# Expert-weight staging moved into the attention buffers with two W1 slots, GELU written straight into the f32r operand, and conditional tail work in the expert phase

A Trainium2 kernel in raw Bass, reviewed for correctness before it was run.

## The reference

~~~python
import numpy as np
import jax
import jax.numpy as jnp
def _softmax(x, axis=-1):
    return jax.nn.softmax(x, axis=axis)
def _gelu(x):
    return jax.nn.gelu(x, approximate=True)
def _silu(x):
    return jax.nn.silu(x)
def _sigmoid(x):
    return jax.nn.sigmoid(x)
def _layernorm(x, axis=-1, eps=1e-05):
    m = jnp.mean(x, axis=axis, keepdims=True)
    v = jnp.var(x, axis=axis, keepdims=True)
    return (x - m) / jnp.sqrt(v + eps)
def _scatter_add(tgt, idx, src, axis=0):
    return tgt.at[idx].add(src)
def _segment_sum(src, seg, n):
    return jax.ops.segment_sum(src, seg, n)
kernel_name = 'mk_xattn_ffn_d1_seqx_r4_ed9e60'
def setup_inputs(seed: int=0):
    np.random.seed(seed)
    _w = jnp.asarray
    def _rec_inputs():
        import jax
        import jax.numpy as jnp
        _rk = jax.random.key(seed)
        x = 7.22e-05 + 1 * jax.random.normal(jax.random.fold_in(_rk, 1), (2, 1024, 256), jnp.float32)
        _lenS = 1024 - jax.random.randint(jax.random.fold_in(_rk, 7), (2,), 0, max(1, 1024 // 4) + 1, jnp.int32)
        _lenS2 = 154 - jax.random.randint(jax.random.fold_in(_rk, 8), (2,), 0, max(1, 154 // 4) + 1, jnp.int32)
        _ctx_1024P = jax.random.normal(jax.random.fold_in(_rk, 11), (2, 16, 256), jnp.float32)
        _ctx_1024c = jax.random.dirichlet(jax.random.fold_in(_rk, 511), 0.3 * jnp.ones((16,), jnp.float32), (2, 154))
        _ctx_1024t = jnp.einsum('bsk,bkd->bsd', _ctx_1024c, _ctx_1024P)
        _ctx_1024t = _ctx_1024t * jax.lax.rsqrt(jnp.mean(jnp.square(_ctx_1024t)) + 1e-12) * 0.953939
        ctx_1024 = 4.13588e-05 + 0.999923 * (_ctx_1024t + 0.3 * jax.random.normal(jax.random.fold_in(_rk, 611), (2, 154, 256), jnp.float32))
        return (x, ctx_1024)
    x, ctx_1024 = _rec_inputs()
    def _L0_xattn_setup():
        import jax, jax.numpy as jnp
        import numpy as np
        D_MODEL = 256
        NUM_HEADS = 16
        D_K = D_MODEL // NUM_HEADS
        key = jax.random.key(seed)
        ks = jax.random.split(key, 12)
        B, S = (4, 512)
        scale = 1.0 / np.sqrt(D_MODEL)
        inp = {'query': jax.random.normal(ks[0], (B, S, D_MODEL), jnp.float32), 'key': jax.random.normal(ks[1], (B, S, D_MODEL), jnp.float32), 'value': jax.random.normal(ks[2], (B, S, D_MODEL), jnp.float32), 'Wq': jax.random.normal(ks[3], (NUM_HEADS, D_MODEL, D_K), jnp.float32) * scale, 'bq': jax.random.normal(ks[4], (NUM_HEADS, D_K), jnp.float32) * 0.01, 'Wk': jax.random.normal(ks[5], (NUM_HEADS, D_MODEL, D_K), jnp.float32) * scale, 'bk': jax.random.normal(ks[6], (NUM_HEADS, D_K), jnp.float32) * 0.01, 'Wv': jax.random.normal(ks[7], (NUM_HEADS, D_MODEL, D_K), jnp.float32) * scale, 'bv': jax.random.normal(ks[8], (NUM_HEADS, D_K), jnp.float32) * 0.01, 'Wo': jax.random.normal(ks[9], (NUM_HEADS * D_K, D_MODEL), jnp.float32) * scale, 'bo': jax.random.normal(ks[10], (D_MODEL,), jnp.float32) * 0.01}
        return inp
    _L0_xattn_all = _L0_xattn_setup()
    _L0_xattn_in = {k: v for k, v in _L0_xattn_all.items() if k in ('Wq', 'bq', 'Wk', 'bk', 'Wv', 'bv', 'Wo', 'bo')}
    del _L0_xattn_all
    def _L0_ffn_setup():
        import jax, jax.numpy as jnp
        import numpy as np
        B, S, D, E, K = (4, 512, 256, 8, 2)
        H = 4 * D
        key = jax.random.key(seed)
        k0, k1, k2, k3 = jax.random.split(key, 4)
        x = jax.random.normal(k0, (B, S, D), dtype=jnp.float32)
        router_w = jax.random.normal(k1, (E, D), dtype=jnp.float32) * 0.02
        w1 = jax.random.normal(k2, (E, H, D), dtype=jnp.float32) * 0.02
        w2 = jax.random.normal(k3, (E, D, H), dtype=jnp.float32) * 0.02
        return {'x': x, 'router_w': router_w, 'w1': w1, 'w2': w2}
    _L0_ffn_all = _L0_ffn_setup()
    _L0_ffn_in = {k: v for k, v in _L0_ffn_all.items() if k in ('router_w', 'w1', 'w2')}
    del _L0_ffn_all
    return {'x': x, 'ctx_1024': ctx_1024, 'L0_xattn_Wq': _L0_xattn_in['Wq'], 'L0_xattn_bq': _L0_xattn_in['bq'], 'L0_xattn_Wk': _L0_xattn_in['Wk'], 'L0_xattn_bk': _L0_xattn_in['bk'], 'L0_xattn_Wv': _L0_xattn_in['Wv'], 'L0_xattn_bv': _L0_xattn_in['bv'], 'L0_xattn_Wo': _L0_xattn_in['Wo'], 'L0_xattn_bo': _L0_xattn_in['bo'], 'L0_ffn_router_w': _L0_ffn_in['router_w'], 'L0_ffn_w1': _L0_ffn_in['w1'], 'L0_ffn_w2': _L0_ffn_in['w2']}
def reference(x, ctx_1024, L0_xattn_Wq, L0_xattn_bq, L0_xattn_Wk, L0_xattn_bk, L0_xattn_Wv, L0_xattn_bv, L0_xattn_Wo, L0_xattn_bo, L0_ffn_router_w, L0_ffn_w1, L0_ffn_w2):
    import jax
    import jax.numpy as jnp
    def _L0_xattn_ref(query, key, value, Wq, bq, Wk, bk, Wv, bv, Wo, bo):
        import jax, jax.numpy as jnp
        import numpy as np
        D_MODEL = 256
        NUM_HEADS = 16
        D_K = D_MODEL // NUM_HEADS
        q = jnp.einsum('bsd,hdk->bhsk', query, Wq) + bq[None, :, None, :]
        k = jnp.einsum('bsd,hdk->bhsk', key, Wk) + bk[None, :, None, :]
        v = jnp.einsum('bsd,hdk->bhsk', value, Wv) + bv[None, :, None, :]
        scores = jnp.einsum('bhqk,bhsk->bhqs', q, k) / jnp.sqrt(jnp.asarray(D_K, q.dtype))
        attn = jax.nn.softmax(scores, axis=-1)
        heads = jnp.einsum('bhqs,bhsk->bhqk', attn, v)
        B, H, S, K = heads.shape
        concat = jnp.transpose(heads, (0, 2, 1, 3)).reshape(B, S, H * K)
        return concat @ Wo + bo
    def _L0_ffn_ref(x, router_w, w1, w2):
        import jax, jax.numpy as jnp
        import numpy as np
        B, S, D, E, K = (4, 512, 256, 8, 2)
        H = 4 * D
        b, s, d = x.shape
        e = router_w.shape[0]
        logits = jnp.einsum('bsd,ed->bse', x, router_w)
        probs = jax.nn.softmax(logits, axis=-1)
        topk_vals, topk_idx = jax.lax.top_k(probs, K)
        x_flat = x.reshape(b * s, d)
        vals = topk_vals.reshape(b * s, K)
        idx = topk_idx.reshape(b * s, K)
        out = jnp.zeros_like(x_flat)
        for eid in range(e):
            w = jnp.sum(jnp.where(idx == eid, vals, jnp.zeros((), x.dtype)), axis=-1)
            h = jax.nn.gelu(x_flat @ w1[eid].T, approximate=False)
            y = h @ w2[eid].T
            out = out + w[:, None] * y
        return out.reshape(b, s, d)
    x = x + _L0_xattn_ref(_layernorm(x, axis=-1), ctx_1024, ctx_1024, L0_xattn_Wq, L0_xattn_bq, L0_xattn_Wk, L0_xattn_bk, L0_xattn_Wv, L0_xattn_bv, L0_xattn_Wo, L0_xattn_bo)
    x = x + _L0_ffn_ref(_layernorm(x, axis=-1), L0_ffn_router_w, L0_ffn_w1, L0_ffn_w2)
    return x
_drawn_inputs = setup_inputs
def setup_inputs(seed=0):
    import zlib
    import numpy as np
    out = dict(_drawn_inputs(seed))
    spreads = {}
    factors = {'L0_xattn_bq': 29.946, 'L0_xattn_bk': 64.0, 'L0_xattn_bv': 6.735, 'L0_xattn_bo': 6.146}
    for name, (base, spread) in spreads.items():
        noise = np.random.default_rng([zlib.crc32(name.encode()), seed]).standard_normal(out[name].shape)
        drawn = base * np.exp(spread * noise) if base else spread * noise
        out[name] = jnp.asarray(drawn.astype(out[name].dtype))
    for name, factor in factors.items():
        out[name] = (out[name] * factor).astype(out[name].dtype)
    return out
~~~

## The kernel before

This version passed the check below.

Parts that the change does not touch are left out, as marked.

~~~python
import numpy as np
import concourse.bass as bass
from concourse import mybir
from contextlib import ExitStack, nullcontext
B, S, D = 2, 1024, 256
KEYS = 154
HEADS, DK = 16, 16
E, HID = 8, 1024
TOK = B * S
P = 128
TILES = TOK // P
KC = D // P
REM = KEYS - P
GH = P // DK
GROUPS = HEADS // GH
QUADS = HEADS // 4
PAIR = 2 * P
PAIRS = (2 * TOK + E * (PAIR - 1)) // PAIR
SLOTS = 2 * PAIRS
ROW = D + 2
PICKS = 2 * TILES
HJ = HID // P
W1, W2 = KC * HID, HJ * D
WB = W1 + W2
VW = HEADS * 32 + QUADS * 64
EPS = 1e-5
def xattn_moe_kernel(nc, x, ctxT, wq, bq, wk, bk, wv, bv, wo, bo, rwT, wexp,
# ... lines 28 to 30 left out
    ALU, ACT, AX = mybir.AluOpType, mybir.ActivationFunctionType, mybir.AxisListType
    rows = nc.dram_tensor("rows", [TOK + P, ROW], fp32).ap()
    with ExitStack() as ctx:
        def sb(name, shape, dt=fp32):
            return ctx.enter_context(nc.sbuf_tensor(name, shape, dt))
        def sem(name):
            return ctx.enter_context(nc.semaphore(name))
# ... lines 38 to 53 left out
        bo_sb = sb("bo_sb", [P, D])
        half_sb = sb("half_sb", [P, 1])
        XS = sb("XS", [P, TILES * D])
        xs = XS[:, :].rearrange("p (t d) -> p t d", t=TILES)
        LG = sb("LG", [P, TILES, E])
        KBN = B * GROUPS * GH * KEYS
        HT = 2 * HJ * PAIR
        KB = sb("KB", [P, 2 * W1 + 4 * W2 + HT], f32r)
        ws1 = KB[:, 0:2 * W1].rearrange("p (s w) -> p s w", s=2)
        ws2 = KB[:, 2 * W1:2 * W1 + 4 * W2].rearrange("p (e s w) -> p e s w", e=2, s=2)
        kb_hi = KB[:, 0:KBN].rearrange("p (b g j k) -> p b g j k", b=B, g=GROUPS, j=GH)
        kb_lo = KB[:, KBN:2 * KBN].rearrange("p (b g j k) -> p b g j k", b=B, g=GROUPS, j=GH)
        V_all = sb("V_all", [P, B, VW])
        V_cur = sb("V_cur", [P, 2, VW])
        big = sb("big", [P, 2 * (HEADS * KEYS + HEADS * P)])
        DSZ = HEADS * KEYS
        diff = [big[:, u * DSZ:(u + 1) * DSZ].rearrange("p (h k) -> p h k", h=HEADS) for u in range(2)]
        o1 = 2 * DSZ
        pm = [big[:, o1 + u * HEADS * P:o1 + (u + 1) * HEADS * P].rearrange("p (h k) -> p h k", h=HEADS)
              for u in range(2)]
        o2 = o1 + 2 * HEADS * P
        ctx_sb = big[:, 0:KC * B * KEYS].rearrange("p (c n) -> p c n", c=KC)
        wk_sb = big[:, 1024:1024 + KC * D].rearrange("p (c n) -> p c n", c=KC)
        wv_sb = big[:, 2048:2048 + KC * D].rearrange("p (c n) -> p c n", c=KC)
        KT = big[:, 3072:3072 + GROUPS * B * KEYS].rearrange("p (g n) -> p g n", g=GROUPS)
        o3 = 2 * KBN
        KTr = KB[:, o3:o3 + 2 * GROUPS * B * KEYS].rearrange("p (s g n) -> p s g n", s=2, g=GROUPS)
        wraw1, wraw2 = big[:, 0:W1], big[:, W1:WB]
        pr = sb("pr", [P, 2, HEADS, 32])
        PT = sb("PT", [P, 5, 4, P])
        half = sb("half", [P, 4, 64])
        fold = sb("fold", [P, 2, HEADS, 32])
        st1 = sb("st1", [P, 2, 6])
        mv1 = sb("mv1", [P, 2, 4])
        xn = sb("xn", [P, 2, D])
        xnT = sb("xnT", [P, 2, KC, P])
        qf = sb("qf", [P, 2, GROUPS, P])
        o4 = o3 + 2 * GROUPS * B * KEYS
        q_hi = KB[:, o4:o4 + 2 * D].rearrange("p (u g n) -> p u g n", u=2, g=GROUPS)
        q_lo = KB[:, o4 + 2 * D:o4 + 4 * D].rearrange("p (u g n) -> p u g n", u=2, g=GROUPS)
        mx = sb("mx", [P, 2, 4])
        den = sb("den", [P, HEADS])
# ... lines 96 to 98 left out
        OT = sb("OT", [P, 2, GROUPS, P])
# ... lines 100 to 145 left out
        XG = big[:, WB:WB + 4 * ROW].rearrange("p (u c) -> p u c", u=4)
# ... lines 147 to 158 left out
        ps_s = [ctx.enter_context(nc.psum_tensor(f"ps_s{u}", [P, 2, 512], fp32)) for u in range(2)]
        ps_t = [ctx.enter_context(nc.psum_tensor(f"ps_t{u}", [P, 512], fp32)) for u in range(2)]
        ps_a = ctx.enter_context(nc.psum_tensor("ps_a", [P, 512], fp32))
        ps_c = ctx.enter_context(nc.psum_tensor("ps_c", [P, 512], fp32))
# ... lines 163 to 177 left out
        half_made, fold_made, den_made, rec_made, rden_made = (sem(n) for n in
            ("half_made", "fold_made", "den_made", "rec_made", "rden_made"))
        pv_psum, rT_psum, rT_made, OT_made = (sem(n) for n in ("pv_psum", "rT_psum", "rT_made", "OT_made"))
        xb_made, wo_psum, x1_made = sem("xb_made"), sem("wo_psum"), sem("x1_made")
        vcur_made = [sem(f"vcur_made{u}") for u in range(2)]
        x1_stored = [sem(f"x1_stored{u}") for u in range(2)]
        xr_stored = [sem(f"xr_stored{u}") for u in range(2)]
        st2_made, mv2_made, var2_made, rstd2_made, xn2_made = (sem(n) for n in ("st2_made", "mv2_made", "var2_made", "rstd2_made", "xn2_made"))
        xn2T_psum, xn2T_made, lg_psum, lg_made = (sem(n) for n in ("xn2T_psum", "xn2T_made", "lg_psum", "lg_made"))
        r_step, r_shift, r_exp, pick_made, rank_psum = (sem(n) for n in ("r_step", "r_shift", "r_exp", "pick_made", "rank_psum"))
        at_slot_made, at_lane_made, coded_made, codes_psum = (sem(n) for n in
            ("at_slot_made", "at_lane_made", "coded_made", "codes_psum"))
        lane_made, code_made, pairs_made = sem("lane_made"), sem("code_made"), sem("pairs_made")
        w1_loaded, w1_hi, w1_lo = sem("w1_loaded"), sem("w1_hi"), sem("w1_lo")
        w2_loaded, w2_hi, w2_lo = sem("w2_loaded"), sem("w2_hi"), sem("w2_lo")
        xg_loaded = [sem(f"xg_loaded{u}") for u in range(2)]
        xgT_psum, xgT_made, gtok_made, wr1, wrow_made = (sem(n) for n in
            ("xgT_psum", "xgT_made", "gtok_made", "wr1", "wrow_made"))
        up_psum, hid_made, hidT_hi, hidT_lo, xgT_hi = (sem(n) for n in
            ("up_psum", "hid_made", "hidT_hi", "hidT_lo", "xgT_hi"))
        down_psum, low_made, ys_made, added = sem("down_psum"), sem("low_made"), sem("ys_made"), sem("added")
        dve_passed, pool_passed = sem("dve_passed"), sem("pool_passed")
        block = ctx.enter_context(nc.Block())
        LOOP0, LOOP1 = 4, TILES - 2
        def steps(eng, step):
            for t in range(LOOP0):
                step(t, t % 2, t // 2, lambda d, t=t: 0 <= t + d < TILES)
            with eng.Fori(LOOP0 // 2, LOOP1 // 2) as i:
                for u in range(2):
                    step(2 * i + u, u, i, lambda d: True)
            for t in range(LOOP1, TILES + 2):
                step(t, t % 2, t // 2, lambda d, t=t: 0 <= t + d < TILES)
        PARTS1 = [slice(k * HID + h * (HID // 2), k * HID + (h + 1) * (HID // 2)) for h in range(2) for k in range(KC)]
        NP1 = len(PARTS1)
        FF_LOOP = 2 * TOK // PAIR
        def ff_pairs(eng, pair):
            for s in range(4):
                pair(s, s, 0, lambda d: True)
            with eng.Fori(1, FF_LOOP // 4) as i:
                for u in range(4):
                    pair(4 * i + u, u, i, lambda d: True)
            def remaining(s):
                with if_used(eng, s):
                    pair(s, s % 4, s // 4, lambda d: s + d < PAIRS)
                    if s + 1 < PAIRS:
# ... lines 223 to 225 left out
        def block_keys(eng, b, g, made, parts=(0, 1)):
            for part in parts:
                kb = (kb_hi, kb_lo)[part]
                src = KTr[:, part, g, b * KEYS:(b + 1) * KEYS].bitcast(fp32)
                eng.tensor_tensor(kb[:, b, g, :, :], src.unsqueeze(1).to_broadcast([P, GH, KEYS]),
                                  mask_sb[:, :].unsqueeze(2).to_broadcast([P, GH, KEYS]), ALU.mult).then_inc(made, 1)
        def table(t, s):
            return t[0:1, s:s + 1] if isinstance(s, int) else t[0:1, bass.ds(s, 1)]
        def if_used(eng, s):
            if not isinstance(s, int) or s < FF_LOOP:
                return nullcontext()
# ... lines 237 to 241 left out
        def _(sp):
            sp.dma_start(ctx_sb, ctxT.rearrange("(c p) n -> p c n", p=P)).then_inc(ld_k, 16)
            sp.dma_start(wk_sb, wk.rearrange("(c p) n -> p c n", p=P)).then_inc(ld_k, 16)
            sp.dma_start(bk_sb[:, :], bk.rearrange("(g p) -> p g", p=P),
                         allow_slow_non_contiguous=True).then_inc(ld_k, 16)
            sp.dma_start(mask_sb[:, :], headmask).then_inc(ld_k, 16)
            sp.dma_start(wv_sb, wv.rearrange("(c p) n -> p c n", p=P)).then_inc(ld_v, 16)
# ... lines 249 to 258 left out
            def step(t, u, i, has):
                if isinstance(t, int) and t == LOOP0 - 1:
                    sp.wait_ge(v_made, B * 6)
                if has(0):
                    if not isinstance(t, int) or t >= 2:
                        sp.wait_ge(pv_psum, t - 1)
                    src = V_all[:, t // (TILES // B), :] if isinstance(t, int) else \
                        V_all[:, bass.ds(t // (TILES // B), 1), :].squeeze(1)
                    sp.dma_start(V_cur[:, u, :], src).then_inc(vcur_made[u], 16)
                if has(-2):
                    sp.wait_ge(x1_made, t - 1)
                    sp.dma_start(out[bass.ds((t - 2) * P, P), :], x1[:, u, :]).then_inc(x1_stored[u], 16)
                    sp.wait_ge(xn2_made, t - 1)
                    sp.dma_start(rows[bass.ds((t - 2) * P, P), 0:D], xn2[:, u, :]).then_inc(xr_stored[u], 16)
            steps(sp, step)
            sp.wait_ge(t_psum, 5 * TILES)
            sp.wait_ge(fold_made, 5 * TILES)
            for e in range(E):
                if e == 1:
                    sp.wait_ge(wts_made, 1)
                    sp.dma_start(rows[0:TOK, D:D + 2].rearrange("(t p) c -> p t c", p=P), wts[:, :, :],
                                 allow_slow_non_contiguous=True).then_inc(wts_stored, 16)
                    for u in range(2):
                        sp.wait_ge(xg_loaded[u], 32)
                if e:
                    sp.wait_ge(w1_lo, NP1 * e)
                sp.dma_start(wraw1, wexp[e, :, 0:W1]).then_inc(w1_loaded, 16)
                if e:
                    sp.wait_ge(w2_lo, e)
                sp.dma_start(wraw2, wexp[e, :, W1:WB]).then_inc(w2_loaded, 16)
        @block.gpsimd
        def _(pool):
            pool.memset(ones_bf[:, :], 1.0).then_inc(const_made, 1)
            pool.memset(half_sb[:, :], -0.5).then_inc(const_made, 1)
            pool.memset(zero[:, :], 0.0).then_inc(zero_made, 1)
            pool.memset(V_all[:, :, :], 0.0).then_inc(v_zeroed, 1)
            pool.memset(pr[:, :, :, :], 0.0).then_inc(p_zeroed, 1)
            pool.wait_ge(const_made, 2)
            def wait_alone(s, n):
                pool.wait_ge(s, n)
                if not isinstance(n, int):
                    pool.sem_inc(pool_passed, 1)
            def rstd(t, u, stats, made, rstd_made):
                pool.wait_ge(made, t + 1)
                pool.tensor_tensor(stats[:, u, 3:4], stats[:, u, 2:3], half_sb[:, :], ALU.pow).then_inc(rstd_made, 1)
            def xs_tile(t):
                return xs[:, bass.ds(t, 1), :].squeeze(1) if not isinstance(t, int) else xs[:, t, :]
            def split_q(t, u):
                pool.wait_ge(q_hi_made, t + 1)
                if not isinstance(t, int) or t >= 2:
                    wait_alone(s_psum, 4 * (t - 1))
                pool.tensor_tensor(q_lo[:, u, :, :], qf[:, u, :, :], q_hi[:, u, :, :].bitcast(fp32),
                                   ALU.subtract).then_inc(q_split, 1)
            def fold_quad(t, u, q):
                pool.wait_ge(p_made, 4 * t + q + 1)
# ... lines 314 to 364 left out
            for k in range(2):
                picks = slice(k * TILES, (k + 1) * TILES)
                pool.tensor_scalar(pick_code[:, picks], tilecode_sb[:, picks], float(P) * (1 - 2 * k),
                                   lane_1[:, k:k + 1], ALU.mult, ALU.add).then_inc(code_made, 1)
            def gather(u, h):
                n = 2 * (u % 2) + h
                pool.indirect_dma_start(XG[:, n, :], None, rows,
                                        bass.IndirectOffsetOnAxis(gtok[:, n:n + 1], 0)).then_inc(xg_loaded[u % 2], 16)
            pool.wait_ge(zero_stored, 32)
            for u in range(2):
# ... lines 375 to 377 left out
            for u in range(2):
                for h in range(2):
                    gather(u, h)
            for u in range(2):
                pool.wait_ge(x1_stored[u], 16 * TILES // 2)
            def left_by(s):
                wait_alone(gtok_made, s + 2)
                wait_alone(xgT_made, s + 1)
                wait_alone(wrow_made, s + 1)
            left_by(0)
            for h in range(2):
                gather(2, h)
            def pair(s, u, i, has):
                if has(3):
                    left_by(s + 1)
                for h in range(2):
                    if has(3):
                        gather((u + 3) % 4, h)
                    wait_alone(ys_made, 2 * s + h + 1)
                    if h or not isinstance(s, int) or s >= 1:
                        wait_alone(added, 32 * s + 16 * h)
                    pool.indirect_dma_start(out, bass.IndirectOffsetOnAxis(rowtok[:, u, h:h + 1], 0),
                                            ys[:, 2 * (u % 2) + h, :], None, compute_op=ALU.add).then_inc(added, 16)
                if isinstance(s, int) and s >= FF_LOOP:
                    pool.wait_ge(added, 32 * (s + 1))
            pool.wait_ge(pairs_made, 1)
            read_used(pool)
            ff_pairs(pool, pair)
            pool.wait_ge(added, 32 * FF_LOOP)
        @block.scalar
        def _(act):
            def to_cols(v, ap):
                return act.dma_start(ap, v.rearrange("(g p) -> p g", p=P), allow_slow_non_contiguous=True)
            xv = x.rearrange("(t p) d -> p t d", p=P)
            act.dma_start(xs[:, 0:1, :], xv[:, 0:1, :]).then_inc(ld_xa, 16)
# ... lines 413 to 424 left out
            def evac_xnT(t, u):
# ... lines 426 to 428 left out
                act.activation(xnT[:, u, :, :], ps_a[:, 0:KC * P].rearrange("p (c n) -> p c n", c=KC),
                               ACT.Copy).then_inc(xnT_made, 1)
            def evac_q(t, u):
                act.wait_ge(q_psum, t + 1)
# ... lines 433 to 440 left out
                act.wait_ge(qf_made, t + 1)
                act.activation(q_hi[:, u, :, :], qf[:, u, :, :], ACT.Copy).then_inc(q_hi_made, 1)
            evac_xnT(0, 0)
            evac_q(0, 0)
# ... lines 445 to 460 left out
            def evac_t(t, k, u):
                act.wait_ge(t_psum, 5 * t + k + 1)
                if not isinstance(t, int) or t >= 1:
                    act.wait_ge(pv_psum, t)
                act.activation(PT[:, k, :, :], ps_t[(5 * u + k) % 2][:, :].rearrange("p (a n) -> p a n", a=4),
                               ACT.Copy).then_inc(t_made, 1)
            def step(t, u, i, has):
                v = 1 - u
# ... lines 469 to 482 left out
                if has(-2):
# ... lines 484 to 486 left out
                    act.activation(xn2T[:, :, :], ps_c[:, 0:KC * P].rearrange("p (c n) -> p c n", c=KC),
                                   ACT.Copy).then_inc(xn2T_made, 1)
                if has(0):
                    exp(t, u, 2)
                if has(-1):
# ... lines 492 to 494 left out
                    act.activation(rT[:, :, :], ps_a[:, D:2 * D].rearrange("p (g n) -> p g n", g=GROUPS),
                                   ACT.Copy).then_inc(rT_made, 1)
                if has(0):
                    evac_t(t, 0, u)
                    evac_t(t, 1, u)
                    exp(t, u, 3)
                    act.activation(pr[:, u, :, 0:REM], diff[u][:, :, P:KEYS], ACT.Exp).then_inc(pr_made, 1)
            steps(act, step)
            act.wait_ge(r_shift, 1)
            act.activation(r_ex[:, :, :], r_a[:, :, :], ACT.Exp).then_inc(r_exp, 1)
            act.wait_ge(r_shift, 2)
            act.activation(r_e2[:, :], r_s[:, :], ACT.Exp).then_inc(r_exp, 1)
            def split_w1(e):
                act.wait_ge(w1_loaded, 16 * e + 16)
                for cols in PARTS1:
                    act.activation(ws1[:, 0, cols], wraw1[:, cols], ACT.Copy).then_inc(w1_hi, 1)
            def split_w2(e, par):
                act.wait_ge(w2_loaded, 16 * e + 16)
                dst = ws2[:, par, 0, :] if isinstance(par, int) else ws2[:, bass.ds(par, 1), 0, :].squeeze(1)
                act.activation(dst, wraw2, ACT.Copy).then_inc(w2_hi, 1)
            split_w1(0)
            def gelu(s):
                for b in range(4):
                    act.wait_ge(up_psum, 4 * s + b + 1)
                    if not isinstance(s, int) or s >= 1:
                        act.wait_ge(hidT_lo, 4 * s + b - 3)
                    act.activation(hid[:, b, :], ps_s[b // 2][:, b % 2, :], ACT.Gelu).then_inc(hid_made, 1)
            def scale_low(s, u, h):
                act.wait_ge(down_psum, 2 * s + h + 1)
                act.wait_ge(wrow_made, s + 1)
                if not isinstance(s, int) or s >= 1:
                    act.wait_ge(ys_made, 2 * s + h - 1)
                act.activation(y_low[:, h, :], ps_t[h][:, D:2 * D], ACT.Copy,
                               scale=wrow[:, u, h, 3:4]).then_inc(low_made, 1)
            act.wait_ge(wts_made, 1)
            act.activation(r_e2[:, 0:1], lane_sb[:, :], ACT.Gelu)
            split_w2(0, 0)
            act.wait_ge(pairs_made, 1)
            read_used(act)
            to_split = act.value_load(table(t_split, 0), min_val=0, max_val=E * E - 1)
            gelu(0)
            with act.If(to_split > 0):
                split_w1(to_split % E)
            def pair(s, u, i, has):
                if has(1):
                    to_split = act.value_load(table(t_split, s + 1), min_val=0, max_val=E * E - 1)
                    with act.If(to_split >= E):
                        e = to_split // E
                        split_w2(e, e % 2)
                    with if_used(act, s + 1):
                        gelu(s + 1)
                    with act.If(to_split % E > 0):
                        split_w1(to_split % E)
                for h in range(2):
                    scale_low(s, u, h)
            ff_pairs(act, pair)
        @block.vector
        def _(dve):
            def wait_alone(s, n):
                dve.wait_ge(s, n)
                if not isinstance(n, int):
                    dve.sem_inc(dve_passed, 1)
            def x_tile(t):
                return xs[:, t, :] if isinstance(t, int) else xs[:, bass.ds(t, 1), :].squeeze(1)
            def sums1(t, u):
                if not isinstance(t, int) or t >= 2:
# ... lines 561 to 568 left out
            def norm1(t, u):
# ... lines 570 to 572 left out
                dve.tensor_scalar(xn[:, u, :], x_tile(t), mv1[:, u, 0:1], mv1[:, u, 3:4],
                                  ALU.subtract, ALU.mult).then_inc(xn_made, 1)
            def norm2(t, u, i):
                dve.wait_ge(rstd2_made, t + 1)
# ... lines 577 to 579 left out
                dve.tensor_scalar(xn2[:, u, :], x1[:, u, :], mv2[:, u, 0:1], mv2[:, u, 3:4],
                                  ALU.subtract, ALU.mult).then_inc(xn2_made, 1)
            def start1(t, loaded):
                dve.wait_ge(loaded, 16)
# ... lines 584 to 590 left out
            for g in range(GROUPS):
# ... lines 592 to 596 left out
                dve.tensor_tensor(KTr[:, 1, g, :], KT[:, g, :], KTr[:, 0, g, :].bitcast(fp32),
                                  ALU.subtract).then_inc(kt_lo, 1)
            block_keys(dve, 0, 0, kb_made, (0,))
            start1(1, ld_xb)
# ... lines 601 to 621 left out
            def maxima(t, q):
                dve.wait_ge(s_psum, 4 * t + q + 1)
                src, m = split_heads(q)
                dve.tensor_reduce(m, src, AX.X, ALU.max).then_inc(mx_made, 1)
            def shift(t, u, q):
                dve.wait_ge(mx_made, 4 * t + q + 1)
# ... lines 628 to 631 left out
                dve.tensor_tensor(dst, src, m.unsqueeze(3).to_broadcast([P, 2, 2, KEYS]),
                                  ALU.subtract).then_inc(diff_made, 1)
            def step(t, u, i, has):
                v = 1 - u
# ... lines 636 to 716 left out
            then(dve.tensor_copy(before_bf[:, :], before_sb[:, :]))
            def top(src, m, o):
                then(dve.tensor_reduce(m, src, AX.X, ALU.max))
                then(dve.tensor_tensor(r_b[:, :, :], src, bc_t(m), ALU.is_ge))
# ... lines 721 to 737 left out
            top(LG[:, :, :], r_m1[:, :], r_o1[:, :, :])
            dve.tensor_tensor(r_a[:, :, :], LG[:, :, :], bc_t(r_m1[:, :]), ALU.subtract).then_inc(r_shift, 1)
            then(dve.scalar_tensor_tensor(r_rank[:, 0:TILES, :], r_o1[:, :, :], -3e38, LG[:, :, :], ALU.mult, ALU.add))
            top(r_rank[:, 0:TILES, :], r_m2[:, :], r_o2[:, :, :])
            dve.tensor_tensor(r_s[:, :], r_m2[:, :], r_m1[:, :], ALU.subtract).then_inc(r_shift, 1)
            then(dve.memset(r_pick[:, TILES, :], 0.0))
            dve.tensor_tensor(r_pick[:, 0:TILES, :], r_o1[:, :, :], r_o2[:, :, :], ALU.add).then_inc(pick_made, 1)
# ... lines 745 to 755 left out
            for n, d in enumerate((1, 2, 4)):
                then(dve.tensor_tensor(r_p[:, 1 - n % 2, 4:4 + E], r_p[:, n % 2, 4:4 + E],
                                       r_p[:, n % 2, 4 - d:4 + E - d], ALU.add))
            then(dve.tensor_tensor(r_st[:, :], r_p[:, 1, 4:4 + E], r_n[:, :], ALU.subtract))
            then(dve.tensor_scalar(r_base[:, :], r_st[:, :], float(PAIR), None, ALU.mult))
            then(dve.tensor_tensor(r_a[:, :, :], r_rank[:, 0:TILES, :], bc_e(r_base[:, :]), ALU.add))
# ... lines 762 to 775 left out
            then(dve.scalar_tensor_tensor(lane_f[:, :], slot_f[:, :], -float(P),
                                          r_pos[:, :, :].rearrange("p k t -> p (k t)"), ALU.mult, ALU.add))
            for k in range(4):
                picks = slice(8 * k, 8 * k + 8)
                dve.tensor_tensor(at_lane[:, picks, :], count_sb[:, :].unsqueeze(1).to_broadcast([P, 8, P]),
                                  lane_f[:, picks].unsqueeze(2).to_broadcast([P, 8, P]),
                                  ALU.is_equal).then_inc(at_lane_made, 1)
            first_tables()
            dve.tensor_copy(t_used[:, :], r_p[0:1, 1, 3 + E:4 + E]).then_inc(pairs_made, 1)
            def split_w1(e):
                for n, cols in enumerate(PARTS1):
                    dve.wait_ge(w1_hi, NP1 * e + n + 1)
                    dve.tensor_tensor(ws1[:, 1, cols], wraw1[:, cols], ws1[:, 0, cols].bitcast(fp32),
                                      ALU.subtract).then_inc(w1_lo, 1)
            def split_w2(e, par):
                dve.wait_ge(w2_hi, e + 1)
                hi, lo = (ws2[:, par, k, :] if isinstance(par, int) else ws2[:, bass.ds(par, 1), k, :].squeeze(1)
                          for k in range(2))
                dve.tensor_tensor(lo, wraw2, hi.bitcast(fp32), ALU.subtract).then_inc(w2_lo, 1)
            dve.wait_ge(codes_psum, 1)
            code = ps_a[:, 0:SLOTS]
            then(dve.tensor_scalar(t_a[:, :], code, -1.0, None, ALU.mult))
            then(dve.tensor_tensor(t_a[:, :], code, t_a[:, :], ALU.max))
            then(dve.tensor_scalar(t_b[:, :], code, 0.0, lane_1[:, 0:1], ALU.is_equal, ALU.mult))
            dve.scalar_tensor_tensor(gtok[:, :], t_a[:, 0:4], -1.0, t_b[:, 0:4], ALU.add, ALU.add).then_inc(gtok_made, 1)
# ... lines 801 to 804 left out
            def columns(a, s):
                return a[:, 2 * s:2 * s + 2] if isinstance(s, int) else a[:, bass.ds(2 * s, 2)]
            def take_rows(s, u, more):
                dve.wait_ge(xgT_psum, s + 1)
                if not isinstance(s, int) or s >= 2:
                    dve.wait_ge(up_psum, 4 * (s - 1))
                turned = ps_c[:, :].rearrange("p (c n) -> p c n", c=KC)
                dve.tensor_copy(xgT[:, u % 2, 0, :, :], turned).then_inc(xgT_hi, 1)
                n = 2 * (u % 2)
                if more:
                    dve.tensor_copy(gtok[:, n:n + 2], columns(tok_i, s + 2)).then_inc(gtok_made, 1)
                dve.wait_ge(xgT_hi, s + 1)
                dve.tensor_tensor(xgT[:, u % 2, 1, :, :], turned, xgT[:, u % 2, 0, :, :].bitcast(fp32),
                                  ALU.subtract).then_inc(xgT_made, 1)
                if not isinstance(s, int) or s >= 4:
                    dve.wait_ge(added, 32 * (s - 3))
                dve.tensor_tensor(wrow[:, u, :, 0:2], XG[:, n:n + 2, D:D + 2],
                                  t_k[:, 2 * s:2 * s + 2, :] if isinstance(s, int) else t_k[:, bass.ds(2 * s, 2), :],
                                  ALU.mult).then_inc(wr1, 1)
                dve.tensor_copy(rowtok[:, u, :], columns(tok_i, s))
                dve.wait_ge(wr1, s + 1)
                dve.tensor_tensor(wrow[:, u, :, 3], wrow[:, u, :, 0], wrow[:, u, :, 1], ALU.add).then_inc(wrow_made, 1)
            def turn(s, u):
                if not isinstance(s, int) or s >= 2:
                    dve.wait_ge(down_psum, 2 * (s - 1))
                for b in range(4):
                    js = slice(2 * b, 2 * b + 2)
                    src = hid[:, b, :].rearrange("p (j n) -> p j n", j=2)
                    dve.wait_ge(hid_made, 4 * s + b + 1)
                    dve.tensor_copy(hidT[u % 2][:, 0, js, :], src).then_inc(hidT_hi, 1)
                    dve.wait_ge(hidT_hi, 4 * s + b + 1)
                    dve.tensor_tensor(hidT[u % 2][:, 1, js, :], src, hidT[u % 2][:, 0, js, :].bitcast(fp32),
                                      ALU.subtract).then_inc(hidT_lo, 1)
            take_rows(0, 0, True)
            take_rows(1, 1, True)
            split_w2(0, 0)
            read_used(dve)
            to_split = dve.value_load(table(t_split, 0), min_val=0, max_val=E * E - 1)
            turn(0, 0)
            with dve.If(to_split > 0):
                split_w1(to_split % E)
            def pair(s, u, i, has):
                if has(1):
                    to_split = dve.value_load(table(t_split, s + 1), min_val=0, max_val=E * E - 1)
                    with dve.If(to_split >= E):
                        e = to_split // E
                        split_w2(e, e % 2)
                    with if_used(dve, s + 1):
                        turn(s + 1, (u + 1) % 4)
                    with dve.If(to_split % E > 0):
                        split_w1(to_split % E)
                if has(2):
                    take_rows(s + 2, (u + 2) % 4, has(4))
                for h in range(2):
                    dve.wait_ge(low_made, 2 * s + h + 1)
                    if not isinstance(s, int) or s >= 2:
                        dve.wait_ge(added, 32 * (s - 2) + 16 * (h + 1))
                    dve.scalar_tensor_tensor(ys[:, 2 * (u % 2) + h, :], ps_t[h][:, 0:D], wrow[:, u, h, 3:4],
                                             y_low[:, h, :], ALU.mult, ALU.add).then_inc(ys_made, 1)
            ff_pairs(dve, pair)
        @block.tensor
        def _(pe):
            mm = pe.matmul
            def keep_busy(n):
                for _ in range(n):
                    mm(ps_t[0][:, :].rearrange("p (a n) -> p a n", a=4), ones_bf[:, :],
                       ones_bf[:, :].unsqueeze(1).to_broadcast([P, 4, P]), start=True, stop=True)
            pe.wait_ge(const_made, 2)
            keep_busy(12)
# ... lines 874 to 888 left out
            for g in range(GROUPS):
                for c in range(KC):
                    last = mm(ps_s[0][:, g, 0:B * KEYS], wk_sb[:, c, g * P:(g + 1) * P], ctx_sb[:, c, :],
                              start=c == 0, stop=c == KC - 1)
            last.then_inc(k_psum, 1)
# ... lines 894 to 940 left out
            def pv(t, u, i):
# ... lines 942 to 945 left out
                for g in range(GROUPS):
# ... lines 947 to 951 left out
                    for a in range(2):
                        for r in range(4):
                            h = g * GH + 2 * r + a
                            last = mm(ps_a[32 * r:32 * r + 32, cols], V_cur[:, u, 32 * h:32 * h + 32],
                                      PT[:, h // 4, h % 4, :], start=False, stop=True, skip_group_check=True)
                last.then_inc(pv_psum, 1)
            def rec_transposes(t):
                pe.wait_ge(rden_made, t + 1)
# ... lines 960 to 1039 left out
            last.then_inc(codes_psum, 1)
            def row_transposes(s, u):
                pe.wait_ge(xg_loaded[u % 2], 32 * (s // 2) + 32)
                if not isinstance(s, int) or s >= 1:
# ... lines 1044 to 1051 left out
            PARTS = ((0, 0), (1, 0), (0, 1))
            def up(s, u, e):
                pe.wait_ge(xgT_made, s + 1)
                for j in range(HJ):
                    if j % 4 == 0:
                        pe.wait_ge(w1_lo, NP1 * e + 2 * (j // 4) + 2)
                    if j % 2 == 0 and (not isinstance(s, int) or s >= 1):
                        pe.wait_ge(hid_made, 4 * s + j // 2 - 3)
                    for k in range(KC):
                        for n, (a, w) in enumerate(PARTS):
                            last = mm(ps_s[j // 4][:, j // 2 % 2, (j % 2) * PAIR:(j % 2 + 1) * PAIR],
                                      w1[:, w, k, j * P:(j + 1) * P], xgT[:, u % 2, a, k, :],
                                      start=k == 0 and n == 0, stop=k == KC - 1 and n == 2)
                    if j % 2:
                        last.then_inc(up_psum, 1)
            def down(s, u, e):
                par = e % 2
                pe.wait_ge(w2_lo, e + 1)
                for h in range(2):
# ... lines 1071 to 1073 left out
                    for j in range(HJ):
                        if h == 0 and j % 2 == 0:
                            pe.wait_ge(hidT_lo, 4 * s + j // 2 + 1)
                        mm(ps_t[h][:, :].rearrange("p (w d) -> p w d", w=2), hidT[u % 2][:, 0, j, half_rows],
                           w2[:, bass.ds(par, 1), :, j, :].squeeze(1), start=j == 0, stop=j == HJ - 1,
                           skip_group_check=True)
                        last = mm(ps_t[h][:, 0:D], hidT[u % 2][:, 1, j, half_rows],
                                  w2[:, bass.ds(par, 1), 0, j, :].squeeze(1), start=False, stop=j == HJ - 1,
                                  skip_group_check=True)
                    last.then_inc(down_psum, 1)
            keep_busy(20)
            row_transposes(0, 0)
            pe.wait_ge(pairs_made, 1)
            read_used(pe)
            up(0, 0, 0)
            row_transposes(1, 1)
            def pair(s, u, i, has):
                both = pe.value_load(table(t_pair, s), min_val=0, max_val=E * E - 1)
                e0, e1 = both % E, both // E
                if has(1):
                    with if_used(pe, s + 1):
                        up(s + 1, (u + 1) % 4, e1)
                if has(2):
                    row_transposes(s + 2, (u + 2) % 4)
                down(s, u, e0)
            ff_pairs(pe, pair)
def kernel(x, ctx_1024, L0_xattn_Wq, L0_xattn_bq, L0_xattn_Wk, L0_xattn_bk, L0_xattn_Wv, L0_xattn_bv,
           L0_xattn_Wo, L0_xattn_bo, L0_ffn_router_w, L0_ffn_w1, L0_ffn_w2):
    import concourse.bacc as _bacc
    from concourse.bass_utils import run_bass_kernel_spmd as _run
    def laid(a, *order):
        return np.ascontiguousarray(np.asarray(a).transpose(*order)) if order else np.asarray(a)
    w1 = laid(L0_ffn_w1, 0, 2, 1).reshape(E, KC, P, HID).transpose(0, 2, 1, 3).reshape(E, P, KC * HID)
    w2 = laid(L0_ffn_w2, 0, 2, 1).reshape(E, HJ, P, D).transpose(0, 2, 1, 3).reshape(E, P, HJ * D)
    lanes = np.arange(P)
    data = {
# ... lines 1110 to 1119 left out
        "rwT": laid(L0_ffn_router_w, 1, 0),
        "wexp": np.concatenate([w1, w2], axis=2),
        "ident": np.eye(P, dtype=np.float32),
        "headmask": (lanes[:, None] // DK == np.arange(GH)[None]).astype(np.float32),
# ... lines 1124 to 1132 left out
    for name, a in data.items():
        arrays[f"in_{name}"] = np.ascontiguousarray(a)
        args.append(nc.dram_tensor(f"in_{name}", a.shape, mybir.dt.from_np(a.dtype), kind="ExternalInput").ap())
    args.append(nc.dram_tensor("result", [TOK + P, D], mybir.dt.float32, kind="ExternalOutput").ap())
# ... lines 1137 to 1140 left out
~~~

## The change

The change prefetches the next expert's W1 while the current one is being split. It gives `wraw1` two slots laid over `V_all`, `V_cur` and `PT`, which are dead once attention ends. ACT now writes the high half of the hidden activations directly with a second Gelu, so DVE only computes the low half. Gathers, row transposes and row preparation for tail pairs are skipped when the routing tables do not use those pairs.

~~~diff
--- before.py
+++ after.py
@@ -62,10 +62,13 @@
         ws1 = KB[:, 0:2 * W1].rearrange("p (s w) -> p s w", s=2)
         ws2 = KB[:, 2 * W1:2 * W1 + 4 * W2].rearrange("p (e s w) -> p e s w", e=2, s=2)
         kb_hi = KB[:, 0:KBN].rearrange("p (b g j k) -> p b g j k", b=B, g=GROUPS, j=GH)
         kb_lo = KB[:, KBN:2 * KBN].rearrange("p (b g j k) -> p b g j k", b=B, g=GROUPS, j=GH)
-        V_all = sb("V_all", [P, B, VW])
-        V_cur = sb("V_cur", [P, 2, VW])
+        VP = sb("VP", [P, (B + 2) * VW + 5 * 4 * P])
+        V_all = VP[:, 0:B * VW].rearrange("p (b v) -> p b v", b=B)
+        V_cur = VP[:, B * VW:(B + 2) * VW].rearrange("p (u v) -> p u v", u=2)
+        PT = VP[:, (B + 2) * VW:].rearrange("p (k a n) -> p k a n", k=5, a=4)
+        wraw1 = VP[:, 0:2 * W1].rearrange("p (e w) -> p e w", e=2)
         big = sb("big", [P, 2 * (HEADS * KEYS + HEADS * P)])
         DSZ = HEADS * KEYS
         diff = [big[:, u * DSZ:(u + 1) * DSZ].rearrange("p (h k) -> p h k", h=HEADS) for u in range(2)]
         o1 = 2 * DSZ
@@ -77,11 +80,10 @@
         wv_sb = big[:, 2048:2048 + KC * D].rearrange("p (c n) -> p c n", c=KC)
         KT = big[:, 3072:3072 + GROUPS * B * KEYS].rearrange("p (g n) -> p g n", g=GROUPS)
         o3 = 2 * KBN
         KTr = KB[:, o3:o3 + 2 * GROUPS * B * KEYS].rearrange("p (s g n) -> p s g n", s=2, g=GROUPS)
-        wraw1, wraw2 = big[:, 0:W1], big[:, W1:WB]
+        wraw2 = big[:, W1:WB]
         pr = sb("pr", [P, 2, HEADS, 32])
-        PT = sb("PT", [P, 5, 4, P])
         half = sb("half", [P, 4, 64])
         fold = sb("fold", [P, 2, HEADS, 32])
         st1 = sb("st1", [P, 2, 6])
         mv1 = sb("mv1", [P, 2, 4])
@@ -192,10 +194,10 @@
         w2_loaded, w2_hi, w2_lo = sem("w2_loaded"), sem("w2_hi"), sem("w2_lo")
         xg_loaded = [sem(f"xg_loaded{u}") for u in range(2)]
         xgT_psum, xgT_made, gtok_made, wr1, wrow_made = (sem(n) for n in
             ("xgT_psum", "xgT_made", "gtok_made", "wr1", "wrow_made"))
-        up_psum, hid_made, hidT_hi, hidT_lo, xgT_hi = (sem(n) for n in
-            ("up_psum", "hid_made", "hidT_hi", "hidT_lo", "xgT_hi"))
+        up_psum, hid_made, hidT_lo, xgT_hi = (sem(n) for n in
+            ("up_psum", "hid_made", "hidT_lo", "xgT_hi"))
         down_psum, low_made, ys_made, added = sem("down_psum"), sem("low_made"), sem("ys_made"), sem("added")
         dve_passed, pool_passed = sem("dve_passed"), sem("pool_passed")
         block = ctx.enter_context(nc.Block())
         LOOP0, LOOP1 = 4, TILES - 2
@@ -272,21 +274,24 @@
                     sp.dma_start(rows[bass.ds((t - 2) * P, P), 0:D], xn2[:, u, :]).then_inc(xr_stored[u], 16)
             steps(sp, step)
             sp.wait_ge(t_psum, 5 * TILES)
             sp.wait_ge(fold_made, 5 * TILES)
+            sp.wait_ge(pv_psum, TILES)
+            sp.dma_start(wraw1[:, 0, :], wexp[0, :, 0:W1]).then_inc(w1_loaded, 16)
             for e in range(E):
                 if e == 1:
                     sp.wait_ge(wts_made, 1)
                     sp.dma_start(rows[0:TOK, D:D + 2].rearrange("(t p) c -> p t c", p=P), wts[:, :, :],
                                  allow_slow_non_contiguous=True).then_inc(wts_stored, 16)
                     for u in range(2):
                         sp.wait_ge(xg_loaded[u], 32)
                 if e:
-                    sp.wait_ge(w1_lo, NP1 * e)
-                sp.dma_start(wraw1, wexp[e, :, 0:W1]).then_inc(w1_loaded, 16)
-                if e:
                     sp.wait_ge(w2_lo, e)
                 sp.dma_start(wraw2, wexp[e, :, W1:WB]).then_inc(w2_loaded, 16)
+                if e + 1 < E:
+                    if e:
+                        sp.wait_ge(w1_lo, NP1 * e)
+                    sp.dma_start(wraw1[:, (e + 1) % 2, :], wexp[e + 1, :, 0:W1]).then_inc(w1_loaded, 16)
         @block.gpsimd
         def _(pool):
             pool.memset(ones_bf[:, :], 1.0).then_inc(const_made, 1)
             pool.memset(half_sb[:, :], -0.5).then_inc(const_made, 1)
@@ -388,12 +393,13 @@
             for h in range(2):
                 gather(2, h)
             def pair(s, u, i, has):
                 if has(3):
-                    left_by(s + 1)
+                    with if_used(pool, s + 3):
+                        left_by(s + 1)
+                        for h in range(2):
+                            gather((u + 3) % 4, h)
                 for h in range(2):
-                    if has(3):
-                        gather((u + 3) % 4, h)
                     wait_alone(ys_made, 2 * s + h + 1)
                     if h or not isinstance(s, int) or s >= 1:
                         wait_alone(added, 32 * s + 16 * h)
                     pool.indirect_dma_start(out, bass.IndirectOffsetOnAxis(rowtok[:, u, h:h + 1], 0),
@@ -506,19 +512,24 @@
             act.activation(r_e2[:, :], r_s[:, :], ACT.Exp).then_inc(r_exp, 1)
             def split_w1(e):
                 act.wait_ge(w1_loaded, 16 * e + 16)
                 for cols in PARTS1:
-                    act.activation(ws1[:, 0, cols], wraw1[:, cols], ACT.Copy).then_inc(w1_hi, 1)
+                    src = wraw1[:, e % 2, cols] if isinstance(e, int) else wraw1[:, bass.ds(e % 2, 1), cols].squeeze(1)
+                    act.activation(ws1[:, 0, cols], src, ACT.Copy).then_inc(w1_hi, 1)
             def split_w2(e, par):
                 act.wait_ge(w2_loaded, 16 * e + 16)
                 dst = ws2[:, par, 0, :] if isinstance(par, int) else ws2[:, bass.ds(par, 1), 0, :].squeeze(1)
                 act.activation(dst, wraw2, ACT.Copy).then_inc(w2_hi, 1)
             split_w1(0)
-            def gelu(s):
+            def gelu(s, u):
+                if not isinstance(s, int) or s >= 2:
+                    act.wait_ge(down_psum, 2 * (s - 1))
                 for b in range(4):
                     act.wait_ge(up_psum, 4 * s + b + 1)
                     if not isinstance(s, int) or s >= 1:
                         act.wait_ge(hidT_lo, 4 * s + b - 3)
+                    act.activation(hidT[u % 2][:, 0, 2 * b:2 * b + 2, :],
+                                   ps_s[b // 2][:, b % 2, :].rearrange("p (j n) -> p j n", j=2), ACT.Gelu)
                     act.activation(hid[:, b, :], ps_s[b // 2][:, b % 2, :], ACT.Gelu).then_inc(hid_made, 1)
             def scale_low(s, u, h):
                 act.wait_ge(down_psum, 2 * s + h + 1)
                 act.wait_ge(wrow_made, s + 1)
@@ -531,9 +542,9 @@
             split_w2(0, 0)
             act.wait_ge(pairs_made, 1)
             read_used(act)
             to_split = act.value_load(table(t_split, 0), min_val=0, max_val=E * E - 1)
-            gelu(0)
+            gelu(0, 0)
             with act.If(to_split > 0):
                 split_w1(to_split % E)
             def pair(s, u, i, has):
                 if has(1):
@@ -541,9 +552,9 @@
                     with act.If(to_split >= E):
                         e = to_split // E
                         split_w2(e, e % 2)
                     with if_used(act, s + 1):
-                        gelu(s + 1)
+                        gelu(s + 1, (u + 1) % 4)
                     with act.If(to_split % E > 0):
                         split_w1(to_split % E)
                 for h in range(2):
                     scale_low(s, u, h)
@@ -784,9 +795,10 @@
             dve.tensor_copy(t_used[:, :], r_p[0:1, 1, 3 + E:4 + E]).then_inc(pairs_made, 1)
             def split_w1(e):
                 for n, cols in enumerate(PARTS1):
                     dve.wait_ge(w1_hi, NP1 * e + n + 1)
-                    dve.tensor_tensor(ws1[:, 1, cols], wraw1[:, cols], ws1[:, 0, cols].bitcast(fp32),
+                    src = wraw1[:, e % 2, cols] if isinstance(e, int) else wraw1[:, bass.ds(e % 2, 1), cols].squeeze(1)
+                    dve.tensor_tensor(ws1[:, 1, cols], src, ws1[:, 0, cols].bitcast(fp32),
                                       ALU.subtract).then_inc(w1_lo, 1)
             def split_w2(e, par):
                 dve.wait_ge(w2_hi, e + 1)
                 hi, lo = (ws2[:, par, k, :] if isinstance(par, int) else ws2[:, bass.ds(par, 1), k, :].squeeze(1)
@@ -823,39 +835,35 @@
                                   ALU.mult).then_inc(wr1, 1)
                 dve.tensor_copy(rowtok[:, u, :], columns(tok_i, s))
                 dve.wait_ge(wr1, s + 1)
                 dve.tensor_tensor(wrow[:, u, :, 3], wrow[:, u, :, 0], wrow[:, u, :, 1], ALU.add).then_inc(wrow_made, 1)
-            def turn(s, u):
-                if not isinstance(s, int) or s >= 2:
-                    dve.wait_ge(down_psum, 2 * (s - 1))
+            def low_part(s, u):
                 for b in range(4):
                     js = slice(2 * b, 2 * b + 2)
-                    src = hid[:, b, :].rearrange("p (j n) -> p j n", j=2)
                     dve.wait_ge(hid_made, 4 * s + b + 1)
-                    dve.tensor_copy(hidT[u % 2][:, 0, js, :], src).then_inc(hidT_hi, 1)
-                    dve.wait_ge(hidT_hi, 4 * s + b + 1)
-                    dve.tensor_tensor(hidT[u % 2][:, 1, js, :], src, hidT[u % 2][:, 0, js, :].bitcast(fp32),
-                                      ALU.subtract).then_inc(hidT_lo, 1)
+                    dve.tensor_tensor(hidT[u % 2][:, 1, js, :], hid[:, b, :].rearrange("p (j n) -> p j n", j=2),
+                                      hidT[u % 2][:, 0, js, :].bitcast(fp32), ALU.subtract).then_inc(hidT_lo, 1)
             take_rows(0, 0, True)
-            take_rows(1, 1, True)
-            split_w2(0, 0)
             read_used(dve)
             to_split = dve.value_load(table(t_split, 0), min_val=0, max_val=E * E - 1)
-            turn(0, 0)
+            take_rows(1, 1, True)
             with dve.If(to_split > 0):
                 split_w1(to_split % E)
+            low_part(0, 0)
+            split_w2(0, 0)
             def pair(s, u, i, has):
                 if has(1):
                     to_split = dve.value_load(table(t_split, s + 1), min_val=0, max_val=E * E - 1)
                     with dve.If(to_split >= E):
                         e = to_split // E
                         split_w2(e, e % 2)
                     with if_used(dve, s + 1):
-                        turn(s + 1, (u + 1) % 4)
+                        low_part(s + 1, (u + 1) % 4)
                     with dve.If(to_split % E > 0):
                         split_w1(to_split % E)
                 if has(2):
-                    take_rows(s + 2, (u + 2) % 4, has(4))
+                    with if_used(dve, s + 2):
+                        take_rows(s + 2, (u + 2) % 4, has(4))
                 for h in range(2):
                     dve.wait_ge(low_made, 2 * s + h + 1)
                     if not isinstance(s, int) or s >= 2:
                         dve.wait_ge(added, 32 * (s - 2) + 16 * (h + 1))
@@ -1093,9 +1101,10 @@
                 if has(1):
                     with if_used(pe, s + 1):
                         up(s + 1, (u + 1) % 4, e1)
                 if has(2):
-                    row_transposes(s + 2, (u + 2) % 4)
+                    with if_used(pe, s + 2):
+                        row_transposes(s + 2, (u + 2) % 4)
                 down(s, u, e0)
             ff_pairs(pe, pair)
 def kernel(x, ctx_1024, L0_xattn_Wq, L0_xattn_bq, L0_xattn_Wk, L0_xattn_bk, L0_xattn_Wv, L0_xattn_bv,
            L0_xattn_Wo, L0_xattn_bo, L0_ffn_router_w, L0_ffn_w1, L0_ffn_w2):
~~~

## The check

The check is the build for the chip, then a run in the instruction-level simulator with its race detector on. The run must end, and the outputs must be finite and agree with the reference within bounds. The ways it can end:

A. it passes
B. a data race: two accesses to the same memory (SBUF, PSUM or DRAM) that nothing orders, a PSUM bank conflict among them
C. a semaphore race: a wait that different increments can meet, or an increment or clear that is not ordered with a wait and can change what the wait sees
D. deadlock or hang: instructions wait on each other for ever, whether the build finds the cycle, the simulator stops, or the run times out
E. NaN or inf turns up in an output or on the way
F. wrong values: finite, but they differ from the reference by more than the check allows
G. a read of memory that was never written or still holds another tile's data, or an access out of bounds
H. the build refuses the kernel: no space, an operand or instruction that the hardware rules do not allow, or a check of the builder such as low-precision accumulation
I. the chip stops the program with an error

## The review, before the run

**Overlay `VP`.** `(B+2)*VW + 5*4*P` = 3072 + 2560 = 5632 floats, and `wraw1` needs 2*2048 = 4096. The total SBUF size is unchanged, and everything in it is fp32.
- Slot 0 (0:2048) covers `V_all` and part of `V_cur`. Slot 1 (2048:4096) covers the rest of `V_cur` and the start of `PT`.
- SP now waits `sp.wait_ge(pv_psum, TILES)`. `pv` increments once per tile, so every PE read of `V_cur` and `PT` is finished. The `V_all` to `V_cur` copies must also have landed, because `pv` consumes them. Safe.

**Slot reuse in `wraw1`.** Expert e+1 overwrites the slot of e-1 after `sp.wait_ge(w1_lo, NP1 * e)`. That covers DVE's read of e-1, and ACT's read precedes it through `w1_hi`. The bytes are safe against overwrite.

**Semaphore `w1_loaded`.** This place deserves the least trust.
- Before the change, each W1 load was issued after `w1_lo >= NP1*e`. The previous load had therefore been consumed, and only one was in flight.
- Now SP issues load 0, then in trip e=0 the W2 load, then load 1. The only guard before load 1 is `if e: sp.wait_ge(...)`, which is skipped at e=0. Loads 0 and 1 are both in flight, and each does `.then_inc(w1_loaded, 16)`.
- ACT's `split_w1(0)` waits `w1_loaded >= 16`. Each load contributes up to sixteen separate +1 completions, so 10 from load 0 and 6 from load 1 satisfy the wait with slot 0 incomplete.
- The Trainium skill's page "DMA: Bandwidth & Descriptors" describes this case. It says completion is not FIFO per issuing engine, and it asks for one semaphore per in-flight slot.
- The pattern repeats. Load 3 waits for `w1_lo >= 8`, which proves expert 1 was split but not that load 2 landed. ACT's wait for 48 can then be met partly by load 3.
- Elsewhere the kernel keeps such transfers apart with `vcur_made[u]`, `x1_stored[u]`, `xr_stored[u]`, `xg_loaded[u]` and `ld_xa`/`ld_xb`. `w1_loaded` was left single while its buffer became double.
- No line orders load 1's increment after ACT's first wait.

**Double Gelu.** ACT waits `down_psum >= 2*(s-1)` before rewriting `hidT[u % 2]`, so down(s-2) is done. The preceding `scale_low(s-2)` already waited for that value, so no cycle arises. The high write carries no increment, but the later Gelu on the same in-order engine signals `hid_made`. `ps_s` is released only by that second read. The low half is `hid` minus the rounded value, as before.

**`hid` and `hidT` low half.** ACT waits `hidT_lo >= 4*s+b-3`. DVE waits `hid_made >= 4*s+b+1`, which carries ACT's `down_psum` wait. Safe.

**New DVE order.** `split_w1` for the next expert now precedes `low_part(0, 0)`. It needs ACT to finish `gelu(0, 0)`, which at s=0 waits only on `up_psum`. up(0) needs xgT and expert 0's W1, not the low half. Load 1 is unconditional, so there is no cycle. `split_w2(0, 0)` still comes before `pair(0)`, so SP's `w2_lo >= 1` is reached.

**Tail conditions.** FF_LOOP is 16 and PAIRS is 23.
- In the dynamic loop `if_used` is a null context, so gathers reach pair 18, and transposes and `take_rows` reach 17.
- In the tail, gather s+3 runs only if s+3 is used, which implies s+1 is used. `take_rows(s+1)` therefore ran, and `left_by(s+1)` sees `gtok_made >= s+3`.
- Transpose and `take_rows` for s+2 share one condition. An unread final gather existed before.

**Indices and build.** `bass.ds(e % 2, 1)` stays within two slots, and the same form is already used for `ws2`. `hidT_hi` has no visible remaining user.

**Chances.** The remaining doubt is whether the detector treats two loads issued on the same queue as ordered.

A 0.16, B 0.06, C 0.70, D 0.03, E 0.005, F 0.015, G 0.01, H 0.015, I 0.005

Forecast: C

## The result

The version failed with a semaphore race.

~~~text
SemaphoreRace: Activation (I-1429) waits for semaphore $185 w1_loaded >= 16, which can be met by SP (I-168) (incremented it to 16) and also by SP (I-170) (incremented it to 32): on hardware the wait may pass after either.
~~~

## The repair

A later version passed the same check. Against the failing version:

~~~diff
--- before.py
+++ after.py
@@ -282,18 +282,19 @@
                     sp.wait_ge(wts_made, 1)
                     sp.dma_start(rows[0:TOK, D:D + 2].rearrange("(t p) c -> p t c", p=P), wts[:, :, :],
                                  allow_slow_non_contiguous=True).then_inc(wts_stored, 16)
                     for u in range(2):
                         sp.wait_ge(xg_loaded[u], 32)
                 if e:
                     sp.wait_ge(w2_lo, e)
                 sp.dma_start(wraw2, wexp[e, :, W1:WB]).then_inc(w2_loaded, 16)
                 if e + 1 < E:
+                    sp.wait_ge(w1_loaded, 16 * (e + 1))
                     if e:
                         sp.wait_ge(w1_lo, NP1 * e)
                     sp.dma_start(wraw1[:, (e + 1) % 2, :], wexp[e + 1, :, 0:W1]).then_inc(w1_loaded, 16)
         @block.gpsimd
         def _(pool):
             pool.memset(ones_bf[:, :], 1.0).then_inc(const_made, 1)
             pool.memset(half_sb[:, :], -0.5).then_inc(const_made, 1)
             pool.memset(zero[:, :], 0.0).then_inc(zero_made, 1)
             pool.memset(V_all[:, :, :], 0.0).then_inc(v_zeroed, 1)
~~~

## Why

The fault is that two DMA loads count on `w1_loaded` while both are in flight. The added SP code reads, in order:

- `sp.dma_start(wraw1[:, 0, :], wexp[0, :, 0:W1]).then_inc(w1_loaded, 16)`, before the loop;
- in trip e = 0, `sp.dma_start(wraw2, wexp[e, :, W1:WB]).then_inc(w2_loaded, 16)`;
- still in trip e = 0, `sp.dma_start(wraw1[:, (e + 1) % 2, :], wexp[e + 1, :, 0:W1]).then_inc(w1_loaded, 16)`.

The waits inside the loop stand under `if e == 1:` or `if e:`, so trip 0 issues load 1 without waiting for load 0. Three DMAs then stand in a row with no wait between them. This fits the numbers in the message: SP I-168 takes the semaphore to 16 and I-170 takes it to 32.

The waiter is `act.wait_ge(w1_loaded, 16 * e + 16)` in `split_w1(0)`, which is `>= 16`. Increments of either load can meet it. It therefore does not prove that load 0, whose slot ACT reads next, is complete.

The earlier version had the same semaphore and the same wait. There, `sp.wait_ge(w1_lo, NP1 * e)` stood before every load except the first. DVE raises `w1_lo` only after `w1_hi`, and ACT raises `w1_hi` only after its wait on `w1_loaded` has passed. Load e could therefore start only after the wait for load e-1 was over. The second slot let the loads run one expert ahead and removed that ordering.

Later trips have the same hole. In trip e, `w1_lo >= NP1 * e` covers the splits of experts 0 to e-1. At e = 2 that is 8, which proves experts 0 and 1 were split and says nothing about load 2. SP's `w2_lo >= 2` says nothing about it either, and load 3 could then help to meet ACT's wait for 48. The tool reported only the wait for 16.

The repair is the one added line `sp.wait_ge(w1_loaded, 16 * (e + 1))` before each prefetch. In trip e exactly e+1 W1 loads have been issued, so their full total is 16·(e+1). SP passes only when all of them have landed. The next load can only add above that value, so ACT's wait for expert e can be met by nothing but loads 0 to e.

This is a cure, because it orders the real transfers. The line stands outside `if e:`, so it covers trip 0 and the later trips alike. It cannot block for ever, since it waits only on loads SP has already issued. The prefetch survives: the added line does not make load e+1 wait for the split of expert e.

The repair leaves alone the `VP` overlay, the second Gelu into `hidT`, the new DVE order and the `if_used` guards, and that version passed. `w2_loaded` needs no such line: each W2 load after the first waits for `w2_lo >= e`, so the previous one has been consumed.

A semaphore per slot would be another way to separate the loads (not run). A version with the wait in trip 0 alone was not run either, so whether the check would then report a later load is not shown.

## On a chip

It could do harm on a chip: the Trainium skill's page "DMA: Bandwidth & Descriptors" says that early engine completions of a second DMA on a shared semaphore can fill the count, and that this was seen on trn2 as stale partitions. ACT and DVE could then split stale W1 bytes and the outputs could be wrong. Nothing shown ran this kernel on a chip, and the 1 MiB W2 load queued between loads 0 and 1 may make the window narrow at the first wait.

## The review in hindsight

The review was right. The deciding step was to count the loads that can be open at once: "The only guard before load 1 is `if e: sp.wait_ge(...)`, which is skipped at e=0." From there it took ACT's wait for 16 and showed a mix, 10 increments from load 0 and 6 from load 1, that meets it too early.

Its example is possible even though each DMA engine handles load 0 before load 1, because engines can run apart from each other. It also saw that later trips repeat the hole, and the repair covers that with the same line.

It kept two questions apart for `wraw1`: whether bytes are overwritten too early, which `w1_lo` prevents, and whether a count proves arrival, which it does not. That separation put the weight on C and not on B. Its one open doubt, whether loads on the same queue count as ordered, is settled by the message: they do not. No real flaw shows in the parts that the runs test.

## What to carry to other kernels

When a buffer goes from one slot to two so that loads can run ahead, check its completion semaphore as well as its bytes. A count shared by loads in flight does not say which one landed, even when one engine issued them all in order. Check that the issuer waits for the full total of the loads already issued, or that each slot has its own semaphore and a slot's next load cannot start before the wait on its last one has passed. Trace the first trip separately, since guards such as `if e:` drop the wait exactly there.
